# A change to a kernel

A Trainium2 kernel in raw Bass for eight cores. Each change is traced through the code before it is run; then its result is given, and at the end why.

## The inputs

From the reference program:

~~~python
kernel_name = 'mk_recurrent_d1_jaxref_1024_4e6351'
~~~

The reference program's inputs, by name, type and shape, before any split over the cores:

~~~text
L0_attn_x: float32 [2, 8192, 1024]
L0_attn_Wq: float32 [1024, 1024]
L0_attn_bq: float32 [1024]
L0_attn_Wk: float32 [1024, 1024]
L0_attn_bk: float32 [1024]
L0_attn_Wv: float32 [1024, 1024]
L0_attn_bv: float32 [1024]
L0_attn_Wo: float32 [1024, 1024]
L0_attn_bo: float32 [1024]
L0_ffn_W_fc: float32 [4096, 1024]
L0_ffn_ln_w: float32 [4096]
L0_ffn_ln_b: float32 [4096]
L0_ffn_W_proj: float32 [1024, 4096]
~~~

## The kernel

This version passes the check below. Parts that the changes do not touch are left out, as marked.

~~~python
import numpy as np
from contextlib import ExitStack
import ml_dtypes
import concourse.bass as bass
import concourse.mybir as mybir
F32 = mybir.dt.float32
BF16 = mybir.dt.bfloat16
AF = mybir.ActivationFunctionType
ALU = mybir.AluOpType
AXX = mybir.AxisListType.X
D = 1024
HP = 8
FF = 4096
HCN = FF // 128
SEQ = 8192
NG = SEQ // 512
OWN = SEQ // 4
LN_EPS = 1e-5
ABS_EPS = 1e-6
def build():
    nc = bass.Bass("TRN2", target_bir_lowering=False)
    def inp(name, shape, dt=F32):
        return nc.dram_tensor(name, shape, dt, kind="ExternalInput").ap()
    x_kv = inp("x_kv", [SEQ, D])
# ... lines 25 to 27 left out
    Wo = inp("Wo", [D, D])
    bq_c = inp("bq_c", [128, 8])
    bk_c = inp("bk_c", [128, 8])
    bv_c = inp("bv_c", [128, 8])
    bo_r = inp("bo_r", [128, D])
    WfT = inp("WfT", [HCN, 128, D])
    WpT = inp("WpT", [HCN, 128, D])
    lnw_i = inp("lnw", [128, HCN])
    lnb_i = inp("lnb", [128, HCN])
    tabk = inp("tabk", [NG, 128, 4096], BF16)
    tabq = inp("tabq", [4, 128, 4096], BF16)
    ind_i = inp("ind", [128, 128], BF16)
    mask_i = inp("mask", [128, 512], BF16)
    y = nc.dram_tensor("y", [OWN, D], F32, kind="ExternalOutput").ap()
# ... lines 42 to 48 stand in the diff
        return es.enter_context(nc.sbuf_tensor(name, shape, dt))
    S = nc.alloc_semaphore
    identb = sb("identb", [128, 128], BF16)
    ones_f = sb("ones_f", [128, 128])
    epscol = sb("epscol", [128, 1])
    ind16 = sb("ind16", [128, 128], BF16)
    masks = sb("masks", [128, 512], BF16)
    bqc = sb("bqc", [128, 8])
    bkc = sb("bkc", [128, 8])
    bvc = sb("bvc", [128, 8])
    lnwc = sb("lnwc", [128, HCN])
    lnbc = sb("lnbc", [128, HCN])
    uacc = sb("uacc", [16, 4])
    udiag = sb("udiag", [16, 16])
# ... lines 63 to 66 left out
    Q_sb = sb("Q_sb", [128, HP * OWN], BF16)
    psS = [es.enter_context(nc.psum_tensor(f"psS{i}", [128, 1024], F32)) for i in range(2)]
    pb = [es.enter_context(nc.psum_tensor(f"pb{i}", [128, 512], F32)) for i in range(4)]
    esA = ExitStack()
    sbA = lambda name, shape, dt=F32: esA.enter_context(nc.sbuf_tensor(name, shape, dt))
# ... lines 72 to 81 left out
    pbb = sbA("pbb", [128, 1024], BF16)
    kr = [sbA(f"kr{i}", [128, 1024], BF16) for i in range(2)]
    sq = [sbA(f"sq{i}", [128, 1024], BF16) for i in range(2)]
    Vst = [sbA(f"Vst{i}", [128, 8 * 4 * 192], BF16) for i in range(2)]
    gt = [sbA(f"gt{i}", [128, D]) for i in range(2)]
    gjunk = sbA("gjunk", [128, D], BF16)
    bst = sbA("bst", [128, 4 * 2 * 6])
    mv = [sbA(f"mv{i}", [128, 8]) for i in range(2)]
    lnv = sbA("lnv", [128, 4])
    rst = [sbA(f"rst{i}", [128, 4]) for i in range(2)]
    esA.close()
    esW = ExitStack()
    wfc = esW.enter_context(nc.sbuf_tensor("wfc", [128, HCN * D], BF16))
    acc1 = esW.enter_context(nc.sbuf_tensor("acc1", [128, D], F32))
# ... lines 96 to 138 stand in the diff
    q_wv = S("q_wv")
    q_wq = S("q_wq")
    q_x = [S(f"q_x{i}") for i in range(4)]
    s_bst = S("bn_stats_done")
    s_mv = S("mean_var_done")
    s_lnv = S("ln_of_var")
    s_rst = S("rstd_done")
    s_xn = S("x_normed")
    s_tr = S("x_transposed")
    s_xev = S("xnT_copied")
    s_xo = S("own_xnT_kept")
    q_xn = S("q_xn")
    q_tab = [S("q_tab0"), S("q_tab1")]
    s_k = S("qk_projected")
# ... lines 153 to 164 left out
    s_gabs = S("gabs_summed")
    s_gd = S("gamma_dve")
    s_gp = S("gamma_pe")
    s_bd = S("bound_dve")
    s_bp = S("bound_pe")
    s_ba = S("bound_act")
    q_kv = [S(f"q_kv{i}") for i in range(4)]
    s_S = S("scores")
    s_ex = S("exps")
    s_mask = S("masked")
    s_pv = S("pv")
    s_ue = S("unit_copied")
    s_nr = S("unit_norm_steps")
    q_wf = [S("q_wf0"), S("q_wf1")]
# ... lines 179 to 198 stand in the diff
    s_si = S("silu_done")
    s_wo = S("wo_done")
    s_o = S("out_steps")
    q_y = [S("q_y0"), S("q_y1")]
    KU = lambda g, p: 4 * g + 4 * (g // 4) + p
    QU = lambda s, p: 20 * s + 16 + p
    NU = 80
    NST = [16 * s + 16 for s in range(4)]
    UNITS = [(q, s) for q in range(8) for s in range(4)]
    G0 = [0]
    for q, s in UNITS:
        G0.append(G0[-1] + NST[s])
    NSTEP = G0[-1]
    STEPS = [(u, q, s, kc, max(0, kc // 4 - 4 * s)) for u, (q, s) in enumerate(UNITS) for kc in range(NST[s])]
    DIAG = [kc >= 16 * s for (u, q, s, kc, a) in STEPS]
# ... lines 214 to 229 stand in the diff
        e.wait_ge(s_vev, 8 * NG)
        e.wait_ge(s_xo, NG)
        e.wait_ge(s_gabs, 64)
        e.wait_ge(s_uk, 2 * NG)
        e.wait_ge(s_bd, 4)
        e.wait_ge(s_gd, 3)
        e.wait_ge(q_ko[0], 16 * 32)
        e.wait_ge(q_ko[1], 16 * 32)
        e.wait_ge(q_vo[0], 16 * 8)
        e.wait_ge(q_vo[1], 16 * 8)
        e.wait_ge(q_xn, 16 * 4)
# ... lines 241 to 256 stand in the diff
                e.wait_ge(s_xn, 4 * (g - 1) + sub + 1)
            r0 = 512 * g + 128 * sub
            e.dma_start(out=xt[:, sub * D:(sub + 1) * D], in_=x_kv[r0:r0 + 128, :]).then_inc(q_x[sub], 16)
        def load_tab(t):
            s, r = divmod(t, 5)
            if t >= 2:
                e.wait_ge(s_rope, 4 * (t - 1))
            src = tabq[s] if r == 4 else tabk[4 * s + r]
            e.dma_start(out=tab[t % 2][:], in_=src).then_inc(q_tab[t % 2], 16)
        def store_k(g, p):
            n = 4 * g + p
            e.wait_ge(s_rope, KU(g, p) + 1)
            e.dma_start(out=K_dram.rearrange("(r f) p c -> f p r c", f=4)[p][:, :, g * 512:(g + 1) * 512],
                        in_=kr[n % 2][:].rearrange("p (r c) -> p r c", r=2)).then_inc(q_ko[n % 2], 16)
# ... lines 271 to 283 left out
        for g in range(NG):
# ... lines 285 to 287 left out
                load_x(g + 2, 0)
                load_x(g + 2, 1)
            store_k(g, 1)
            if g + 2 < NG:
                load_x(g + 2, 2)
                load_x(g + 2, 3)
            store_k(g, 2)
            store_k(g, 3)
            if t + 2 < 20:
                load_tab(t + 2)
            e.wait_ge(s_vev, 8 * (g + 1))
            e.dma_start(out=V_dram.rearrange("q p (c v) -> p q c v", v=192)[:, :, 4 * g:4 * g + 4, :],
                        in_=Vst[g % 2][:].rearrange("p (q c v) -> p q c v", q=8, c=4)).then_inc(q_vo[g % 2], 16)
# ... lines 301 to 344 stand in the diff
        e.memset(identb[:], 0.0).then_inc(s_const, 1)
        e.wait_ge(s_const, 1)
        e.affine_select(out=identb[:], in_=identb[:], compare_op=ALU.not_equal, fill=1.0, base=0,
                        pattern=[[-1, 128]], channel_multiplier=1)
        e.memset(epscol[:], LN_EPS)
        e.memset(uacc[:], 0.0).then_inc(s_const, 1)
        wv = lambda w: w.rearrange("(c p) n -> p c n", p=128)
        wsv = lambda w: w[:].rearrange("p (c n) -> p c n", c=8)
        for p in range(4):
            e.dma_start(out=wsv(Wk_sb)[:, :, 256 * p:256 * (p + 1)],
                        in_=wv(Wk_p)[:, :, 256 * p:256 * (p + 1)]).then_inc(q_wk[p], 16)
            if p == 0:
                e.dma_start(out=wsv(Wv_sb), in_=wv(Wv)).then_inc(q_wv, 16)
        e.dma_start(out=wsv(Wq_sb), in_=wv(Wq_p)).then_inc(q_wq, 16)
        e.memset(ones_f[:], 1.0)
# ... lines 360 to 367 left out
        for g in range(NG):
            s, k = divmod(g, 4)
# ... lines 370 to 375 left out
            if k == 3:
                e.wait_ge(s_xo, 4 * (s + 1))
                e.dma_start(out=xn_dram[s], in_=xo[s % 2][:]).then_inc(q_xn, 16)
            for j in range(4 * g, 4 * g + 4):
                load_g(j)
        proj_over(e)
        def load_w(j):
            src = WfT[j] if j < 32 else WpT[j - 32]
            e.dma_start(out=wfb[j % 2][:], in_=src).then_inc(q_wf[j % 2], 16)
        e.memset(acc1[:], 0.0)
        e.memset(acc0[:], 0.0).then_inc(s_const, 1)
        load_w(0)
        load_w(1)
        for j in range(64):
            e.wait_ge(s_tern, j + 1)
            if j >= 32:
                e.dma_start(out=wp_dram[j - 32], in_=wpo[j % 2][:]).then_inc(q_wp[j % 2], 16)
# ... lines 393 to 400 stand in the diff
            w = 4 * g + sub
            e.wait_ge(s_xn, w + 1)
            if w >= 2:
                e.wait_ge(s_xev, w - 1)
            for fc in range(8):
                tr = e.transpose(tr_ps[w % 2][:, fc * 128:(fc + 1) * 128], xnb[w % 2][:, fc * 128:(fc + 1) * 128],
                                 identb[:])
            tr.then_inc(s_tr, 1)
        def project_k(g, p):
            u = KU(g, p)
            if p == 0:
                e.wait_ge(s_xev, 4 * (g + 1))
            if g == 0:
# ... lines 414 to 416 left out
            for ab, bank in ((0, kA), (1, kB)):
                for fc in range(8):
                    c = fc * D + 256 * p + 128 * ab
                    mm = e.matmul(bank, Wk_sb[:, c:c + 128], xnT[g % 2][:, fc * 512:(fc + 1) * 512],
                                  start=(fc == 0), stop=(fc == 7))
            mm.then_inc(s_k, 1)
        def project_q(s, p):
# ... lines 424 to 433 left out
            for ab in range(2):
                for fc in range(8):
                    c = fc * D + 256 * p + 128 * ab
                    mm = e.matmul(banks[ab], Wq_sb[:, c:c + 128], xo[s % 2][:, fc * 512:(fc + 1) * 512],
                                  start=(fc == 0), stop=(fc == 7))
            mm.then_inc(s_k, 1)
        def project_v(g, sub):
# ... lines 441 to 447 left out
            for fc in range(8):
                for half, bank in ((0, v0), (1, v1)):
                    mm = e.matmul(bank[:], xnT[g % 2][:, fc * 512 + sub * 128:fc * 512 + (sub + 1) * 128],
                                  Wv_sb[:, fc * D + 512 * half:fc * D + 512 * (half + 1)],
                                  start=(fc == 0), stop=(fc == 7))
            mm.then_inc(s_v, 1)
# ... lines 454 to 461 left out
        for g in range(NG):
            more = g + 1 < NG
# ... lines 464 to 468 left out
            if more:
# ... lines 470 to 474 left out
            if more:
# ... lines 476 to 478 left out
            if more:
                transpose_x(g + 1, 2)
            project_v(g, 2)
            if more:
# ... lines 483 to 500 left out
        e.matmul(pb[2][:, 0:16], ones_f[0:16, :], udiag[:], start=True, stop=True).then_inc(s_bp, 1)
        e.wait_ge(s_gd, 1)
        e.matmul(pb[3][:, 0:2], ones_f[:], gs2[:], start=True, stop=True).then_inc(s_gp, 1)
        proj_over(e)
        def scores(G):
            u, q, s, kc, a = STEPS[G]
            if G >= 2:
                e.wait_ge(s_ex, G - 1)
            if kc % 16 == 0 and kc // 16 == s:
                e.wait_ge(q_kv[s], 32 * (q + 1))
            b = psS[G % 2]
            qc = q * OWN + s * 512
            e.matmul(b[:, 128 * a:512], Ksb[0:64, 128 * kc:128 * (kc + 1)], Q_sb[0:64, qc + 128 * a:qc + 512],
                     start=True, stop=True)
            e.matmul(b[:, 512 + 128 * a:1024], Ksb[64:128, 128 * kc:128 * (kc + 1)],
                     Q_sb[64:128, qc + 128 * a:qc + 512], start=True, stop=True,
                     tile_position=(64, 0)).then_inc(s_S, 1)
        def weigh(G):
            u, q, s, kc, a = STEPS[G]
            if DIAG[G]:
                e.wait_ge(s_mask, NDIAG[G + 1])
            else:
                e.wait_ge(s_ex, G + 1)
            first, last = kc == 0, kc == NST[s] - 1
            if first and u:
                e.wait_ge(s_ue, u)
            P = Pb[G % 3]
# ... lines 528 to 586 stand in the diff
            e.wait_ge(s_mv, 4 * (g + 1))
            if g:
                e.wait_ge(s_rst, g)
            if g >= 2:
                e.wait_ge(s_xn, 4 * (g - 1))
            e.activation(out=lnv[:], in_=mv[g % 2][:].rearrange("p (s k) -> p s k", k=2)[:, :, 1], func=AF.Ln,
                         bias=epscol[:]).then_inc(s_lnv, 1)
            e.wait_ge(s_lnv, g + 1)
            e.activation(out=rst[g % 2][:], in_=lnv[:], func=AF.Exp, scale=-0.5).then_inc(s_rst, 1)
        def copy_x(g, sub):
            w = 4 * g + sub
            e.wait_ge(s_tr, w + 1)
            if sub == 0 and g >= 2:
# ... lines 600 to 602 left out
        def copy_qk(u, p, banks, bias):
# ... lines 604 to 606 left out
            for ab in range(2):
                e.activation(out=kab[u % 2][:, 512 * ab:512 * (ab + 1)], in_=banks[ab], func=AF.Identity,
                             bias=bias[:, 2 * p + ab:2 * p + ab + 1]).then_inc(s_kev, 1)
        def copy_v(g, sub):
# ... lines 611 to 614 left out
            for half, bank in ((0, v0), (1, v1)):
                dst = Vst[g % 2][:].rearrange("p (q c k d) -> p q c k d", q=8, c=4, k=3)
                e.copy(out=dst[:, 4 * half:4 * half + 4, sub, 0:3:2, :],
# ... lines 618 to 628 left out
        for g in range(NG):
            more = g + 1 < NG
            copy_qk(KU(g, 0), 0, (kA, kB), bkc)
            if more:
# ... lines 633 to 636 left out
            if more:
                copy_x(g + 1, 0)
            copy_v(g, 1)
            if more:
# ... lines 641 to 643 left out
            if more:
                copy_x(g + 1, 2)
            copy_v(g, 2)
            if more:
# ... lines 648 to 652 left out
            if g % 4 == 3:
                for p in range(4):
                    copy_qk(QU(g // 4, p), p, (kA, kB) if p % 2 == 0 else (v0[:], v1[:]), bqc)
        e.wait_ge(s_bd, 3)
        e.activation(out=bias8[:], in_=bias8[:], func=AF.Ln).then_inc(s_ba, 1)
        e.wait_ge(s_ba, 1)
        e.activation(out=bias8[:], in_=bias8[:], func=AF.Exp, scale=0.5).then_inc(s_ba, 1)
        proj_over(e)
        for G in range(NSTEP):
            u, q, s, kc, a = STEPS[G]
            e.wait_ge(s_S, G + 1)
            if G >= 3:
                e.wait_ge(s_pv, G - 2)
# ... lines 666 to 688 stand in the diff
            for sub in range(4):
                w = 4 * g + sub
                e.wait_ge(q_x[sub], 16 * (g + 1))
                if w >= 4:
                    e.wait_ge(s_mv, w - 3)
                for hf in range(2):
                    e.bn_stats(out=bst[:, 12 * sub + 6 * hf:12 * sub + 6 * hf + 6],
                               in_=xt[:, sub * D + 512 * hf:sub * D + 512 * (hf + 1)]).then_inc(s_bst, 1)
            for sub in range(4):
                w = 4 * g + sub
                e.wait_ge(s_bst, 2 * w + 2)
                if sub == 0 and g >= 2:
                    e.wait_ge(s_rst, g - 1)
                e.bn_aggr(out=mv[g % 2][:, 2 * sub:2 * sub + 2],
                          in_=bst[:, 12 * sub:12 * sub + 12]).then_inc(s_mv, 1)
        def normalise(g, sub):
# ... lines 705 to 708 left out
            e.tensor_scalar(out=xnb[w % 2][:], in0=xt[:, sub * D:(sub + 1) * D], scalar1=mv[g % 2][:, 2 * sub:2 * sub + 1],
                            scalar2=rst[g % 2][:, sub:sub + 1], op0=ALU.subtract, op1=ALU.mult).then_inc(s_xn, 1)
# ... lines 711 to 735 left out
        def rotate_q(s, p):
            rotate(QU(s, p), p, 5 * s + 4,
                   Q_sb[:].rearrange("p (k f t) -> p f k t", k=2, f=4)[:, p, :, s * 512:(s + 1) * 512])
        def max_k(g):
            e.wait_ge(s_ind, KU(g, 3) + 1)
            e.reduce_max(uacc[:, 2:3], ku[0:16, :], axis=AXX).then_inc(s_uk, 1)
            e.wait_ge(s_uk, 2 * g + 1)
            e.tensor_max(uacc[:, 0:1], uacc[:, 0:1], uacc[:, 2:3]).then_inc(s_uk, 1)
        def max_q(s):
            e.wait_ge(s_ind, QU(s, 3) + 1)
            e.reduce_max(uacc[:, 3:4], qu[0:16, :], axis=AXX).then_inc(s_uq, 1)
            e.wait_ge(s_uq, 2 * s + 1)
            e.tensor_max(uacc[:, 1:2], uacc[:, 1:2], uacc[:, 3:4]).then_inc(s_uq, 1)
        stats(0)
        for sub in range(4):
            normalise(0, sub)
        for g in range(NG):
            more = g + 1 < NG
            if more:
                stats(g + 1)
# ... lines 756 to 758 left out
            if more:
# ... lines 760 to 762 left out
            if more:
# ... lines 764 to 780 left out
        e.reduce_sum(gs2[:], gsum[:].rearrange("p (w j) -> p w j", w=2), axis=AXX).then_inc(s_gd, 1)
        e.wait_ge(s_bp, 1)
        e.reduce_max(bias8[:], pb[2][:, 0:16].rearrange("p (q h) -> p q h", h=2), axis=AXX).then_inc(s_bd, 1)
        e.wait_ge(s_gp, 1)
        e.tensor_scalar(out=thr[:, 0:2], in0=pb[3][:, 0:2], scalar1=0.5 / (D * FF), scalar2=0.5 * ABS_EPS,
                        op0=ALU.mult, op1=ALU.add).then_inc(s_gd, 1)
# ... lines 787 to 791 left out
        def ternary(j):
            w, i = j // 32, j % 2
            hc = j % 32
            e.wait_ge(q_wf[i], 16 * (j // 2 + 1))
            if j:
                e.wait_ge(s_tern, j)
            e.tensor_scalar(out=ta[:], in0=wfb[i][:], scalar1=thr[:, w:w + 1], scalar2=None, op0=ALU.is_gt)
            e.tensor_scalar(out=tb[:], in0=wfb[i][:], scalar1=thr[:, 2 + w:3 + w], scalar2=None,
                            op0=ALU.is_lt).then_inc(s_tn, 1)
            e.wait_ge(s_tn, j + 1 if w == 0 else 32 + 3 * hc + 1)
            if w == 0:
                e.tensor_sub(wfc[:, hc * D:(hc + 1) * D], ta[:], tb[:]).then_inc(s_tern, 1)
            else:
                e.tensor_sub(ta[:], ta[:], tb[:]).then_inc(s_tn, 1)
                if hc == 0:
                    e.wait_ge(s_const, 4)
                if hc >= 2:
                    e.wait_ge(q_wp[i], 16 * (hc // 2))
                e.wait_ge(s_tn, 32 + 3 * hc + 2)
                e.tensor_scalar_mul(wpo[i][:], ta[:], lnwc[:, hc:hc + 1]).then_inc(s_tn, 1)
                e.scalar_tensor_tensor(out=acc0[:], in0=ta[:], scalar=lnbc[:, hc:hc + 1], in1=acc0[:],
                                       op0=ALU.mult, op1=ALU.add)
                e.wait_ge(s_tn, 32 + 3 * hc + 3)
                e.tensor_add(acc1[:], acc1[:], wpo[i][:]).then_inc(s_tern, 1)
        def unit_copy(u):
            e.wait_ge(s_pv, G0[u + 1])
            if u:
                e.wait_ge(s_nr, 12 * u)
            e.tensor_copy(out=rs[0:64, :], in_=cA[64:128, :])
            e.tensor_copy(out=rs[64:128, :], in_=cB[0:64, :])
            e.tensor_copy(out=cx[0:64, :], in_=cA[0:64, :])
            e.tensor_copy(out=cx[64:128, :], in_=cB[64:128, :]).then_inc(s_ue, 1)
        def unit_norm(u, k):
            q, s = UNITS[u]
            c = slice(128 * k, 128 * (k + 1))
            qc = q * OWN + s * 512 + 128 * k
            n = 12 * u + 3 * k
            e.wait_ge(s_ue, u + 1)
            e.reciprocal(out=rs[:, c], in_=rs[:, c]).then_inc(s_nr, 1)
            e.wait_ge(s_nr, n + 1)
# ... lines 832 to 841 stand in the diff
                i = kc % 4
                m = masks[:, 128 * i:128 * (i + 1)].rearrange("p (h t) -> p h t", h=1).broadcast_to([128, 2, 128])
                e.tensor_mul(P, P, m).then_inc(s_mask, 1)
            if u and kc in (3, 5, 7, 9):
                unit_norm(u - 1, (kc - 3) // 2)
            if G in PREP:
                ternary(PREP[G])
# ... lines 849 to 912 stand in the diff
        block.scalar(scalar_program)
        block.vector(vector_program)
        block.gpsimd(gpsimd_program)
    es.close()
    return nc
BF = ml_dtypes.bfloat16
def kv_rows(m):
    rows = []
    for g in range(NG):
        for t in [m] + [i for i in range(4) if i != m]:
            rows.append(np.arange((4 * g + t) * 128, (4 * g + t + 1) * 128))
    return np.concatenate(rows)
def own_rows(m):
    return np.concatenate([np.arange((4 * g + m) * 128, (4 * g + m + 1) * 128) for g in range(NG)])
def eo_perm():
    i = np.arange(D // 2).reshape(4, 1, 128)
    return np.concatenate([2 * i, 2 * i + 1], axis=1).reshape(D)
def rope_tables(pos):
    i = np.arange(D // 2, dtype=np.float32)
    fc = np.power(np.float32(10000.0), -2.0 * i / np.float32(D)).astype(np.float32)
    n = len(pos) // 512
    ang = pos.astype(np.float32)[None, :] * fc[:, None]
    cs = np.stack([np.cos(ang), np.sin(ang)], axis=0).reshape(2, 4, 128, n, 512)
    return np.ascontiguousarray(cs.transpose(3, 2, 1, 0, 4)).reshape(n, 128, 4096).astype(BF)
def prep_core(inp, c):
    b, m = divmod(c, 4)
# ... lines 939 to 951 left out
    return {
        "x_kv": np.ascontiguousarray(x[b][rows]),
# ... lines 954 to 960 left out
        "bo_r": np.ascontiguousarray(np.broadcast_to(f("L0_attn_bo"), (128, D))),
        "WfT": np.ascontiguousarray(Wf.reshape(HCN, 128, 8, 128).transpose(0, 3, 2, 1)).reshape(HCN, 128, D),
        "WpT": np.ascontiguousarray(Wp.T).reshape(HCN, 128, D),
        "lnw": np.ascontiguousarray(f("L0_ffn_ln_w").reshape(HCN, 128).T),
        "lnb": np.ascontiguousarray(f("L0_ffn_ln_b").reshape(HCN, 128).T),
# ... lines 966 to 975 left out
def kernel(**inputs):
# ... lines 977 to 981 left out
    for c in range(8):
        b, m = divmod(c, 4)
        out[b][own_rows(m)] = res.results[c]["y"]
    return out
~~~

## The check

Each version is built for the chip and then run in the instruction-level simulator with its race detector on. The run must end, and the outputs must be finite and agree with the reference within bounds. A version can fail by a data race, a semaphore race, a deadlock, NaN or inf, wrong values, a read of memory that it has not written, or a refusal by the build. The simulator fills memory that was never written with NaN and refuses most reads of bytes that still belong to an earlier tile.

## Change 1, to the kernel above

~~~diff
--- before.py
+++ after.py
@@ -42,7 +42,7 @@
     K_dram = nc.dram_tensor("K_dram", [HP, 128, SEQ], BF16).ap()
     V_dram = nc.dram_tensor("V_dram", [HP, 128, 64 * 192], BF16).ap()
     xn_dram = nc.dram_tensor("xn_dram", [4, 128, 4096], BF16).ap()
-    h_dram = nc.dram_tensor("h_dram", [HCN, 128, OWN], BF16).ap()
+    z_dram = nc.dram_tensor("z_dram", [HCN, 128, OWN], F32).ap()
     wp_dram = nc.dram_tensor("wp_dram", [HCN, 128, D], BF16).ap()
     es = ExitStack()
     def sb(name, shape, dt=F32):
@@ -96,43 +96,41 @@
     acc0 = esW.enter_context(nc.sbuf_tensor("acc0", [128, D], F32))
     esB = ExitStack()
     sbB = lambda name, shape, dt=F32: esB.enter_context(nc.sbuf_tensor(name, shape, dt))
+    xn5 = [sbB(f"xn5{i}", [128, 4096], BF16) for i in range(2)]
+    zst = [sbB(f"zst{i}", [128, 512]) for i in range(4)]
+    wfb = [sbB(f"wfb{i}", [128, D]) for i in range(2)]
+    ta = sbB("ta", [128, D], BF16)
+    tb = sbB("tb", [128, D], BF16)
+    wpo = [sbB(f"wpo{i}", [128, D], BF16) for i in range(2)]
     Ksb = sbB("Ksb", [128, SEQ], BF16)
     Vsb = sbB("Vsb", [128, 64 * 192], BF16)
     Pb = [sbB(f"Pb{i}", [128, 1024], BF16) for i in range(3)]
     rs = sbB("rs", [128, 512])
     cx = sbB("cx", [128, 512])
-    wfb = [sbB(f"wfb{i}", [128, D]) for i in range(2)]
-    ta = sbB("ta", [128, D], BF16)
-    tb = sbB("tb", [128, D], BF16)
-    wpo = [sbB(f"wpo{i}", [128, D], BF16) for i in range(2)]
     esB.close()
-    esC = ExitStack()
-    sbC = lambda name, shape, dt=F32: esC.enter_context(nc.sbuf_tensor(name, shape, dt))
-    wpp = sbC("wpp", [128, HCN * D], BF16)
-    meanc = sbC("meanc", [128, 16])
-    negmu = sbC("negmu", [128, 16])
-    varc = sbC("varc", [128, 16])
-    rstdc = sbC("rstdc", [128, 16])
-    esC1 = ExitStack()
-    sbC1 = lambda name, shape, dt=F32: esC1.enter_context(nc.sbuf_tensor(name, shape, dt))
-    xn5 = [sbC1(f"xn5{i}", [128, 4096], BF16) for i in range(2)]
-    hbuf = [sbC1(f"hbuf{i}", [128, 512], BF16) for i in range(4)]
-    hsq = sbC1("hsq", [128, 512], BF16)
-    has = [sbC1(f"has{i}", [128, 512]) for i in range(2)]
-    haq = [sbC1(f"haq{i}", [128, 512]) for i in range(2)]
-    esC1.close()
-    esC.close()
-    esW.close()
     esD = ExitStack()
     sbD = lambda name, shape, dt=F32: esD.enter_context(nc.sbuf_tensor(name, shape, dt))
+    zb = [sbD(f"zb{i}", [128, D]) for i in range(3)]
     wo_sb = sbD("wo_sb", [128, 8 * D], BF16)
-    hcol = [sbD(f"hcol{i}", [128, HCN * 128], BF16) for i in range(2)]
     bob = sbD("bob", [128, D])
+    t1 = [sbD(f"t1{i}", [128, 512]) for i in range(2)]
+    hT = [sbD(f"hT{i}", [128, HCN * 256], BF16) for i in range(2)]
+    hsq = [sbD(f"hsq{i}", [128, D], BF16) for i in range(2)]
+    hs = sbD("hs", [128, D])
+    hq = sbD("hq", [128, D])
+    hs1 = sbD("hs1", [128, 256])
+    hq1 = sbD("hq1", [128, 256])
     xf = [sbD(f"xf{i}", [128, D]) for i in range(2)]
     out = [sbD(f"out{i}", [128, D]) for i in range(2)]
-    t1 = [sbD(f"t1{i}", [128, 512]) for i in range(2)]
-    gg = [sbD(f"gg{i}", [128, 512]) for i in range(2)]
+    meanc = sbD("meanc", [128, 16])
+    negmu = sbD("negmu", [128, 16])
+    varc = sbD("varc", [128, 16])
+    rstdc = sbD("rstdc", [128, 16])
     esD.close()
+    esW.close()
+    esW2 = ExitStack()
+    wpp = esW2.enter_context(nc.sbuf_tensor("wpp", [128, HCN * D], BF16))
+    esW2.close()
     s_const = S("const_by_gpsimd")
     q_const = S("q_const")
     q_wk = [S(f"q_wk{i}") for i in range(4)]
@@ -179,20 +177,24 @@
     s_tn = S("ternary_steps")
     s_tern = S("ternary_done")
     q_wp = [S("q_wp0"), S("q_wp1")]
+    q_xt = [S("q_xt0"), S("q_xt1")]
+    s_f = S("fc_done")
+    s_zc = S("fc_copied")
+    q_z = [S(f"q_z{i}") for i in range(4)]
     q_w2 = S("q_w2")
     q_wo = S("q_wo")
-    q_xt = [S("q_xt0"), S("q_xt1")]
-    s_f = S("fc_done")
+    q_bo = S("q_bo")
+    q_zb = [S(f"q_zb{i}") for i in range(3)]
     s_gelu = S("gelu_done")
-    s_hs = S("h_stat_steps")
+    s_hsq = S("h_squared")
+    s_ha = S("h_added")
+    s_hqa = S("h2_added")
+    s_hr = S("h_sums_folded")
     s_cp = S("c_rows_pe")
     s_cc = S("c_rows_copied")
     s_st = S("h_stats_pe")
     s_sd = S("h_stats_dve")
     s_sa = S("h_stats_act")
-    q_h = [S(f"q_h{i}") for i in range(4)]
-    q_bo = S("q_bo")
-    q_c = [S("q_c0"), S("q_c1")]
     q_f = [S("q_f0"), S("q_f1")]
     s_pj = S("proj_done")
     s_t = S("t_steps")
@@ -214,16 +216,22 @@
     NDIAG = [0]
     for d in DIAG:
         NDIAG.append(NDIAG[-1] + d)
-    PREP = {}
-    for q in range(8):
-        for k, (s, kc) in enumerate(((1, 2), (1, 10), (2, 2), (2, 12), (2, 22), (3, 2), (3, 16), (3, 30))):
-            PREP[G0[4 * q + s] + kc] = 8 * q + k
+    PREP = {4 + 8 * j: j for j in range(32)}
+    PREP.update({324 + 18 * j: 32 + j for j in range(32)})
+    FILL0, FILL1 = 64, 1168
+    SLOTS = [(4 - a) + 1 if FILL0 <= G < FILL1 else 0 for G, (u, q, s, kc, a) in enumerate(STEPS)]
+    FILL = [8 * 4 * HCN * sum(SLOTS[:G]) // sum(SLOTS) for G in range(NSTEP + 1)]
+    FDONE = [next(G for G in range(NSTEP) if FILL[G + 1] >= 8 * n + 8) for n in range(4 * HCN)]
+    BLOCKS_AT = {G: [n for n in range(4 * HCN) if FDONE[n] == G] for G in set(FDONE)}
+    FREE_AT = {G0[4 * q + 3] + 16 * r + 15: (q + 1, r) for q in range(7) for r in range(4)}
     tr_ps = [psS[0][:, 0:512].bitcast(BF16), psS[0][:, 512:1024].bitcast(BF16)]
     kA, kB = psS[1][:, 0:512], psS[1][:, 512:1024]
     v0, v1 = pb[0], pb[1]
     ku, qu = pb[2], pb[3]
     cA, cB = pb[0], pb[1]
-    fps = [pb[2][:, 0:512], pb[3][:, 0:512], psS[0][:, 0:512], psS[0][:, 512:1024]]
+    fps = [pb[2], pb[3]]
+    cps = [psS[0][:, 0:512], psS[0][:, 512:1024]]
+    stp = pb[0]
     wop = [psS[1][:, 0:512], psS[1][:, 512:1024]]
     def proj_over(e):
         e.wait_ge(s_ind, NU)
@@ -241,16 +249,15 @@
     def attn_over(e):
         e.wait_ge(s_pv, NSTEP)
         e.wait_ge(s_nr, 12 * 32)
+    def ffn1_over(e):
+        e.wait_ge(s_f, 4 * HCN)
+        e.wait_ge(s_zc, 4 * HCN)
+        for i in range(4):
+            e.wait_ge(q_z[i], 16 * HCN)
+    def prep_over(e):
         e.wait_ge(s_tern, 64)
         e.wait_ge(q_wp[0], 16 * 16)
         e.wait_ge(q_wp[1], 16 * 16)
-    def ffn1_over(e):
-        e.wait_ge(s_f, 4 * HCN)
-        e.wait_ge(s_hs, 3 * 4 * HCN)
-        e.wait_ge(s_sd, 4)
-        e.wait_ge(s_sa, 2)
-        for i in range(4):
-            e.wait_ge(q_h[i], 16 * HCN)
     def sync_program(e):
         def load_x(g, sub):
             if g:
@@ -301,44 +308,57 @@
             if g % 4 == 3 and t + 3 < 20:
                 load_tab(t + 3)
         proj_over(e)
-        for q in range(8):
-            for r in range(4):
-                if q:
-                    e.wait_ge(s_pv, G0[4 * (q - 1) + 3] + 16 * r + 16)
-                e.dma_start(out=Ksb[:, 2048 * r:2048 * (r + 1)],
-                            in_=K_dram[q, :, 2048 * r:2048 * (r + 1)]).then_inc(q_kv[r], 16)
-                e.dma_start(out=Vsb[:, 16 * 192 * r:16 * 192 * (r + 1)],
-                            in_=V_dram[q, :, 16 * 192 * r:16 * 192 * (r + 1)]).then_inc(q_kv[r], 16)
+        e.dma_start(out=xn5[0][:], in_=xn_dram[0]).then_inc(q_xt[0], 16)
+        e.dma_start(out=xn5[1][:], in_=xn_dram[1]).then_inc(q_xt[1], 16)
+        def load_kv(q, r):
+            e.dma_start(out=Ksb[:, 2048 * r:2048 * (r + 1)],
+                        in_=K_dram[q, :, 2048 * r:2048 * (r + 1)]).then_inc(q_kv[r], 16)
+            e.dma_start(out=Vsb[:, 16 * 192 * r:16 * 192 * (r + 1)],
+                        in_=V_dram[q, :, 16 * 192 * r:16 * 192 * (r + 1)]).then_inc(q_kv[r], 16)
+        for r in range(4):
+            load_kv(0, r)
+        for G in range(NSTEP):
+            for n in BLOCKS_AT.get(G, []):
+                tt, hc = divmod(n, HCN)
+                e.wait_ge(s_zc, n + 1)
+                e.dma_start(out=z_dram[hc, :, tt * 512:(tt + 1) * 512], in_=zst[n % 4][:]).then_inc(q_z[n % 4], 16)
+                if hc == HCN - 1 and tt + 2 < 4:
+                    e.wait_ge(s_f, n + 1)
+                    e.dma_start(out=xn5[tt % 2][:], in_=xn_dram[tt + 2]).then_inc(q_xt[tt % 2], 16)
+            if G in FREE_AT:
+                e.wait_ge(s_pv, G + 1)
+                load_kv(*FREE_AT[G])
+        ffn1_over(e)
+        prep_over(e)
+        for i in range(8):
+            e.dma_start(out=wpp[:].rearrange("p (c n) -> p c n", c=HCN)[:, 4 * i:4 * i + 4, :],
+                        in_=wp_dram.rearrange("c p n -> p c n")[:, 4 * i:4 * i + 4, :]).then_inc(q_w2, 16)
+        def load_z(k):
+            b, i = divmod(k, 8)
+            if k >= 3:
+                e.wait_ge(s_gelu, k - 2)
+            e.dma_start(out=zb[k % 3][:].rearrange("p (c t) -> p c t", c=4),
+                        in_=z_dram.rearrange("c p t -> p c t")[:, 4 * i:4 * i + 4, 256 * b:256 * (b + 1)]
+                        ).then_inc(q_zb[k % 3], 16)
+        def load_xf(tc):
+            if tc >= 2:
+                e.wait_ge(s_o, 8 * (tc - 1))
+            e.dma_start(out=xf[tc % 2][:], in_=x_kv[tc * 512:tc * 512 + 128, :]).then_inc(q_f[tc % 2], 16)
+        for k in range(3):
+            load_z(k)
         attn_over(e)
-        for tt in range(4):
-            if tt < 2:
-                e.dma_start(out=xn5[tt][:], in_=xn_dram[tt]).then_inc(q_xt[tt], 16)
-        e.dma_start(out=wpp[:].rearrange("p (c n) -> p c n", c=HCN),
-                    in_=wp_dram.rearrange("c p n -> p c n")).then_inc(q_w2, 16)
-        for n in range(4 * HCN):
-            tt, hc = divmod(n, HCN)
-            e.wait_ge(s_gelu, n + 1)
-            e.dma_start(out=h_dram[hc, :, tt * 512:(tt + 1) * 512], in_=hbuf[n % 4][:]).then_inc(q_h[n % 4], 16)
-            if hc == HCN - 1 and tt + 2 < 4:
-                e.wait_ge(s_f, n + 1)
-                e.dma_start(out=xn5[tt % 2][:], in_=xn_dram[tt + 2]).then_inc(q_xt[tt % 2], 16)
-        ffn1_over(e)
-        def load_tok(tc):
-            if tc >= 2:
-                e.wait_ge(s_pj, 2 * (tc - 1))
-            e.dma_start(out=hcol[tc % 2][:].rearrange("p (c t) -> p c t", c=HCN),
-                        in_=h_dram[:, :, tc * 128:(tc + 1) * 128].rearrange("c p t -> p c t")).then_inc(q_c[tc % 2], 16)
-            if tc >= 2:
-                e.wait_ge(s_o, 6 * (tc - 1))
-            e.dma_start(out=xf[tc % 2][:], in_=x_kv[tc * 512:tc * 512 + 128, :]).then_inc(q_f[tc % 2], 16)
-        load_tok(0)
-        e.dma_start(out=bob[:], in_=bo_r).then_inc(q_bo, 16)
-        load_tok(1)
+        load_xf(0)
+        load_xf(1)
+        for k in range(3, 8):
+            load_z(k)
         for tc in range(16):
-            e.wait_ge(s_o, 6 * (tc + 1))
+            if tc < 14:
+                for k in range(8 + 4 * tc, 12 + 4 * tc):
+                    load_z(k)
+            e.wait_ge(s_o, 8 * (tc + 1))
             e.dma_start(out=y[tc * 128:(tc + 1) * 128, :], in_=out[tc % 2][:]).then_inc(q_y[tc % 2], 16)
             if tc + 2 < 16:
-                load_tok(tc + 2)
+                load_xf(tc + 2)
         e.wait_ge(q_y[0], 16 * 8)
         e.wait_ge(q_y[1], 16 * 8)
     def gpsimd_program(e):
@@ -393,8 +413,21 @@
             if j + 2 < 64:
                 load_w(j + 2)
         ffn1_over(e)
+        prep_over(e)
         e.dma_start(out=wo_sb[:].rearrange("p (c n) -> p c n", c=8),
                     in_=Wo.rearrange("(c p) n -> p c n", p=128)).then_inc(q_wo, 16)
+        e.dma_start(out=bob[:], in_=bo_r).then_inc(q_bo, 16)
+        e.wait_ge(s_pv, NSTEP)
+        for k in range(64):
+            b = k // 8
+            e.wait_ge(s_hsq, k + 1)
+            if k % 8 == 0:
+                if b:
+                    e.wait_ge(s_hr, 2 * b)
+                e.tensor_copy(out=hq[:], in_=hsq[k % 2][:]).then_inc(s_hqa, 1)
+            else:
+                e.wait_ge(s_hqa, k)
+                e.tensor_add(hq[:], hq[:], hsq[k % 2][:]).then_inc(s_hqa, 1)
     def tensor_program(e):
         e.wait_ge(s_const, 2)
         def transpose_x(g, sub):
@@ -528,59 +561,82 @@
             e.matmul(cA[:, 128 * a:512], Vsb[:, 192 * kc:192 * kc + 128], P[:, 128 * a:512], start=first, stop=last)
             e.matmul(cB[:, 128 * a:512], Vsb[:, 192 * kc + 64:192 * kc + 192], P[:, 512 + 128 * a:1024],
                      start=first, stop=last).then_inc(s_pv, 1)
+        def ffn_in(k):
+            n, fc = divmod(k, 8)
+            tt, hc = divmod(n, HCN)
+            if fc == 0:
+                if hc == 0:
+                    e.wait_ge(q_xt[tt % 2], 16 * (tt // 2 + 1))
+                if tt == 0:
+                    e.wait_ge(s_tern, hc + 1)
+                if n >= 2:
+                    e.wait_ge(s_zc, n - 1)
+            mm = e.matmul(fps[n % 2][:], wfc[:, hc * D + fc * 128:hc * D + (fc + 1) * 128],
+                          xn5[tt % 2][:, fc * 512:(fc + 1) * 512], start=(fc == 0), stop=(fc == 7))
+            if fc == 7:
+                mm.then_inc(s_f, 1)
         for G in range(NSTEP + 2):
             if G < NSTEP:
                 scores(G)
+                for k in range(FILL[G], FILL[G + 1]):
+                    ffn_in(k)
             if G >= 2:
                 weigh(G - 2)
-        attn_over(e)
+        e.wait_ge(s_ex, NSTEP)
+        prep_over(e)
         for i, a in enumerate((acc1, acc1, acc0, acc0)):
-            e.matmul(fps[i], ones_f[:], a[:, 512 * (i % 2):512 * (i % 2) + 512], start=True, stop=True).then_inc(s_cp, 1)
-        def stats(tt):
-            e.wait_ge(s_hs, 3 * HCN * (tt + 1))
-            for k in range(4):
-                e.matmul(pb[0][:, 4 * tt + k:4 * tt + k + 1], has[tt % 2][:, 128 * k:128 * (k + 1)], ones_f[:, 0:1],
+            if i >= 2:
+                e.wait_ge(s_cc, i - 1)
+            e.matmul(cps[i % 2], ones_f[:], a[:, 512 * (i % 2):512 * (i % 2) + 512],
+                     start=True, stop=True).then_inc(s_cp, 1)
+        def out_proj(k):
+            tc, half = divmod(k, 2)
+            if k == 0:
+                e.wait_ge(q_wo, 16)
+            if k % 8 == 0:
+                e.wait_ge(s_nr, 12 * (28 + tc // 4 + 1))
+            if k >= 2:
+                e.wait_ge(s_o, 4 * (k - 2) + 2)
+            for cc in range(8):
+                mm = e.matmul(wop[half], Q_sb[:, cc * OWN + tc * 128:cc * OWN + (tc + 1) * 128],
+                              wo_sb[:, cc * D + half * 512:cc * D + (half + 1) * 512],
+                              start=(cc == 0), stop=(cc == 7))
+            mm.then_inc(s_wo, 1)
+        def ffn_out(k):
+            tc, half = divmod(k, 2)
+            b = tc // 2
+            if k == 0:
+                e.wait_ge(q_w2, 16 * 8)
+                e.wait_ge(s_zc, 4 * HCN)
+            if k >= 2:
+                e.wait_ge(s_t, 2 * k - 3)
+            for hc in range(HCN):
+                if k % 4 == 0 and hc % 4 == 0:
+                    e.wait_ge(s_gelu, 8 * b + hc // 4 + 1)
+                c = hc * 256 + (tc % 2) * 128
+                mm = e.matmul(fps[half][:], hT[b % 2][:, c:c + 128],
+                              wpp[:, hc * D + half * 512:hc * D + (half + 1) * 512],
+                              start=(hc == 0), stop=(hc == HCN - 1))
+            mm.then_inc(s_pj, 1)
+        def stats(b):
+            e.wait_ge(s_hr, 2 * (b + 1))
+            if b == 0:
+                e.wait_ge(s_ue, 32)
+            else:
+                e.wait_ge(s_sd, 4 * b)
+            for t in range(2):
+                e.matmul(stp[:, 2 * b + t:2 * b + t + 1], hs1[:, 128 * t:128 * (t + 1)], ones_f[:, 0:1],
                          start=True, stop=True)
-                mm = e.matmul(pb[1][:, 4 * tt + k:4 * tt + k + 1], haq[tt % 2][:, 128 * k:128 * (k + 1)],
-                              ones_f[:, 0:1], start=True, stop=True)
+                mm = e.matmul(stp[:, 16 + 2 * b + t:17 + 2 * b + t], hq1[:, 128 * t:128 * (t + 1)], ones_f[:, 0:1],
+                              start=True, stop=True)
             mm.then_inc(s_st, 1)
-        for n in range(4 * HCN):
-            tt, hc = divmod(n, HCN)
-            if hc == 0:
-                e.wait_ge(q_xt[tt % 2], 16 * (tt // 2 + 1))
-            if n < 4:
-                e.wait_ge(s_cc, n + 1)
-            else:
-                e.wait_ge(s_gelu, n - 3)
-            for fc in range(8):
-                mm = e.matmul(fps[n % 4], wfc[:, hc * D + fc * 128:hc * D + (fc + 1) * 128],
-                              xn5[tt % 2][:, fc * 512:(fc + 1) * 512], start=(fc == 0), stop=(fc == 7))
-            mm.then_inc(s_f, 1)
-            if tt and hc == 3:
-                stats(tt - 1)
-        stats(3)
-        ffn1_over(e)
-        e.wait_ge(q_w2, 16)
         for tc in range(16):
-            e.wait_ge(q_c[tc % 2], 16 * (tc // 2 + 1))
-            for half in range(2):
-                k = 2 * tc + half
-                if k >= 2:
-                    e.wait_ge(s_t, 2 * k - 3)
-                for hc in range(HCN):
-                    mm = e.matmul(fps[half], hcol[tc % 2][:, hc * 128:(hc + 1) * 128],
-                                  wpp[:, hc * D + half * 512:hc * D + (half + 1) * 512],
-                                  start=(hc == 0), stop=(hc == HCN - 1))
-                mm.then_inc(s_pj, 1)
-                if k == 0:
-                    e.wait_ge(q_wo, 16)
-                if k >= 2:
-                    e.wait_ge(s_o, 3 * (k - 2) + 1)
-                for cc in range(8):
-                    mm = e.matmul(wop[half], Q_sb[:, cc * OWN + tc * 128:cc * OWN + (tc + 1) * 128],
-                                  wo_sb[:, cc * D + half * 512:cc * D + (half + 1) * 512],
-                                  start=(cc == 0), stop=(cc == 7))
-                mm.then_inc(s_wo, 1)
+            out_proj(2 * tc)
+            out_proj(2 * tc + 1)
+            ffn_out(2 * tc)
+            if tc % 2 == 0:
+                stats(tc // 2)
+            ffn_out(2 * tc + 1)
     def scalar_program(e):
         e.wait_ge(s_const, 2)
         def rstd(g):
@@ -666,23 +722,56 @@
             e.activation(out=Pb[G % 3][:].rearrange("p (h t) -> p h t", h=2)[:, :, 128 * a:512],
                          in_=psS[G % 2][:].rearrange("p (h t) -> p h t", h=2)[:, :, 128 * a:512],
                          func=AF.Exp, scale=0.125, bias=bias8[:, q:q + 1]).then_inc(s_ex, 1)
-        attn_over(e)
-        for n in range(4 * HCN):
-            e.wait_ge(s_f, n + 1)
-            if n >= 4:
-                e.wait_ge(q_h[n % 4], 16 * (n // 4))
-                e.wait_ge(s_hs, 3 * (n - 3))
-            e.activation(out=hbuf[n % 4][:], in_=fps[n % 4], func=AF.Gelu).then_inc(s_gelu, 1)
-        e.wait_ge(s_sd, 4)
-        e.activation(out=varc[:], in_=varc[:], func=AF.Ln, bias=epscol[:]).then_inc(s_sa, 1)
-        e.wait_ge(s_sa, 1)
-        e.activation(out=rstdc[:], in_=varc[:], func=AF.Exp, scale=-0.5).then_inc(s_sa, 1)
-        ffn1_over(e)
-        for k in range(32):
+        def gelu(k):
+            b, i = divmod(k, 8)
+            h = hT[b % 2][:, 1024 * i:1024 * (i + 1)]
+            e.wait_ge(q_zb[k % 3], 16 * (k // 3 + 1))
+            if i == 0 and b >= 2:
+                e.wait_ge(s_pj, 4 * (b - 1))
+                e.wait_ge(s_ha, 8 * (b - 1))
+            e.activation(out=h, in_=zb[k % 3][:], func=AF.Gelu).then_inc(s_gelu, 1)
+            if k == 0:
+                e.wait_ge(s_pv, NSTEP)
+            if k >= 2:
+                e.wait_ge(s_hqa, k - 1)
+            e.wait_ge(s_gelu, k + 1)
+            e.activation(out=hsq[k % 2][:], in_=h, func=AF.Square).then_inc(s_hsq, 1)
+        def rstd_h(b):
+            e.wait_ge(s_sd, 4 * (b + 1))
+            e.activation(out=varc[:, 2 * b:2 * b + 2], in_=varc[:, 2 * b:2 * b + 2], func=AF.Ln,
+                         bias=epscol[:]).then_inc(s_sa, 1)
+            e.wait_ge(s_sa, 2 * b + 1)
+            e.activation(out=rstdc[:, 2 * b:2 * b + 2], in_=varc[:, 2 * b:2 * b + 2], func=AF.Exp,
+                         scale=-0.5).then_inc(s_sa, 1)
+        def gate(k):
+            tc, half = divmod(k, 2)
             e.wait_ge(s_t, 2 * k + 2)
-            if k >= 2:
-                e.wait_ge(s_o, 3 * (k - 2) + 2)
-            e.activation(out=gg[k % 2][:], in_=t1[k % 2][:], func=AF.Silu).then_inc(s_si, 1)
+            if half == 0 and tc >= 2:
+                e.wait_ge(q_y[tc % 2], 16 * (tc // 2))
+            e.activation(out=out[tc % 2][:, 512 * half:512 * (half + 1)], in_=t1[k % 2][:], func=AF.Tanh,
+                         scale=0.5).then_inc(s_si, 1)
+        for k in range(8):
+            gelu(k)
+        e.wait_ge(s_nr, 12 * 32)
+        for b in range(8):
+            more = b + 1 < 8
+            if more:
+                gelu(8 * b + 8)
+                gelu(8 * b + 9)
+            rstd_h(b)
+            if more:
+                gelu(8 * b + 10)
+                gelu(8 * b + 11)
+            gate(4 * b)
+            if more:
+                gelu(8 * b + 12)
+                gelu(8 * b + 13)
+            gate(4 * b + 1)
+            if more:
+                gelu(8 * b + 14)
+                gelu(8 * b + 15)
+            gate(4 * b + 2)
+            gate(4 * b + 3)
     def vector_program(e):
         e.wait_ge(s_const, 2)
         def stats(g):
@@ -832,10 +921,17 @@
             e.tensor_mul(cx[:, c], cx[:, c], rs[:, c]).then_inc(s_nr, 1)
             e.wait_ge(s_nr, n + 2)
             e.tensor_scalar_add(Q_sb[:, qc:qc + 128], cx[:, c], bvc[:, q:q + 1]).then_inc(s_nr, 1)
+        def ffn_copy(n):
+            e.wait_ge(s_f, n + 1)
+            if n >= 4:
+                e.wait_ge(q_z[n % 4], 16 * (n // 4))
+            e.tensor_copy(out=zst[n % 4][:], in_=fps[n % 2][:]).then_inc(s_zc, 1)
         for G in range(NSTEP):
             u, q, s, kc, a = STEPS[G]
             if kc == 0 and u:
                 unit_copy(u - 1)
+            for n in BLOCKS_AT.get(G, []):
+                ffn_copy(n)
             if DIAG[G]:
                 e.wait_ge(s_ex, G + 1)
                 P = Pb[G % 3][:].rearrange("p (h t) -> p h t", h=2)[:, :, 128 * a:128 * (a + 1)]
@@ -849,64 +945,96 @@
         unit_copy(31)
         for k in range(4):
             unit_norm(31, k)
-        attn_over(e)
         for i, d in enumerate((acc1, acc1, acc0, acc0)):
             e.wait_ge(s_cp, i + 1)
-            e.tensor_copy(out=d[:, 512 * (i % 2):512 * (i % 2) + 512], in_=fps[i]).then_inc(s_cc, 1)
-        for n in range(4 * HCN):
-            tt, hc = divmod(n, HCN)
-            e.wait_ge(s_gelu, n + 1)
-            if n:
-                e.wait_ge(s_hs, 3 * n)
-            if hc == 0 and tt >= 2:
-                e.wait_ge(s_st, tt - 1)
-            h, hs, hq = hbuf[n % 4], has[tt % 2], haq[tt % 2]
-            e.tensor_mul(hsq[:], h[:], h[:]).then_inc(s_hs, 1)
-            if hc == 0:
-                e.tensor_copy(out=hs[:], in_=h[:]).then_inc(s_hs, 1)
-                e.wait_ge(s_hs, 3 * n + 1)
-                e.tensor_copy(out=hq[:], in_=hsq[:]).then_inc(s_hs, 1)
+            e.tensor_copy(out=d[:, 512 * (i % 2):512 * (i % 2) + 512], in_=cps[i % 2]).then_inc(s_cc, 1)
+        e.wait_ge(q_bo, 16)
+        def add_h(k):
+            b, i = divmod(k, 8)
+            h = hT[b % 2][:, 1024 * i:1024 * (i + 1)]
+            e.wait_ge(s_gelu, k + 1)
+            if i == 0:
+                if b:
+                    e.wait_ge(s_hr, 2 * b)
+                e.tensor_copy(out=hs[:], in_=h).then_inc(s_ha, 1)
             else:
-                e.tensor_add(hs[:], hs[:], h[:]).then_inc(s_hs, 1)
-                e.wait_ge(s_hs, 3 * n + 1)
-                e.tensor_add(hq[:], hq[:], hsq[:]).then_inc(s_hs, 1)
-        e.wait_ge(s_st, 4)
-        e.tensor_scalar_mul(meanc[:], pb[0][:, 0:16], 1.0 / FF).then_inc(s_sd, 1)
-        e.wait_ge(s_sd, 1)
-        e.tensor_scalar_mul(negmu[:], meanc[:], -1.0).then_inc(s_sd, 1)
-        e.tensor_mul(meanc[:], meanc[:], meanc[:]).then_inc(s_sd, 1)
-        e.wait_ge(s_sd, 3)
-        e.scalar_tensor_tensor(out=varc[:], in0=pb[1][:, 0:16], scalar=1.0 / FF, in1=meanc[:],
-                               op0=ALU.mult, op1=ALU.subtract).then_inc(s_sd, 1)
-        ffn1_over(e)
-        e.wait_ge(q_bo, 16)
+                e.wait_ge(s_ha, k)
+                e.tensor_add(hs[:], hs[:], h).then_inc(s_ha, 1)
+        def fold(b):
+            e.wait_ge(s_ha, 8 * (b + 1))
+            if b:
+                e.wait_ge(s_st, b)
+            e.reduce_sum(hs1[:], hs[:].rearrange("p (c t) -> p t c", c=4), axis=AXX).then_inc(s_hr, 1)
+            e.wait_ge(s_hqa, 8 * (b + 1))
+            e.reduce_sum(hq1[:], hq[:].rearrange("p (c t) -> p t c", c=4), axis=AXX).then_inc(s_hr, 1)
+        def h_stats(b):
+            c = slice(2 * b, 2 * b + 2)
+            e.wait_ge(s_st, b + 1)
+            e.tensor_scalar_mul(meanc[:, c], stp[:, 2 * b:2 * b + 2], 1.0 / FF).then_inc(s_sd, 1)
+            e.wait_ge(s_sd, 4 * b + 1)
+            e.tensor_scalar_mul(negmu[:, c], meanc[:, c], -1.0).then_inc(s_sd, 1)
+            e.tensor_mul(meanc[:, c], meanc[:, c], meanc[:, c]).then_inc(s_sd, 1)
+            e.wait_ge(s_sd, 4 * b + 3)
+            e.scalar_tensor_tensor(out=varc[:, c], in0=stp[:, 16 + 2 * b:18 + 2 * b], scalar=1.0 / FF,
+                                   in1=meanc[:, c], op0=ALU.mult, op1=ALU.subtract).then_inc(s_sd, 1)
         def gate_in(k):
             tc, half = divmod(k, 2)
             c = slice(512 * half, 512 * (half + 1))
+            t = t1[k % 2]
             e.wait_ge(s_pj, k + 1)
+            if k % 4 == 0:
+                e.wait_ge(s_sa, 2 * (tc // 2 + 1))
             if k >= 2:
-                e.wait_ge(s_si, k - 1)
-            e.scalar_tensor_tensor(out=t1[k % 2][:], in0=acc1[:, c], scalar=negmu[:, tc:tc + 1], in1=fps[half],
+                e.wait_ge(s_o, 4 * (k - 1))
+            e.scalar_tensor_tensor(out=t[:], in0=acc1[:, c], scalar=negmu[:, tc:tc + 1], in1=fps[half][:],
                                    op0=ALU.mult, op1=ALU.add).then_inc(s_t, 1)
             e.wait_ge(s_t, 2 * k + 1)
-            e.scalar_tensor_tensor(out=t1[k % 2][:], in0=t1[k % 2][:], scalar=rstdc[:, tc:tc + 1], in1=acc0[:, c],
+            e.scalar_tensor_tensor(out=t[:], in0=t[:], scalar=rstdc[:, tc:tc + 1], in1=acc0[:, c],
                                    op0=ALU.mult, op1=ALU.add).then_inc(s_t, 1)
-        for k in range(32):
+        def gate_out(k):
             tc, half = divmod(k, 2)
             c = slice(512 * half, 512 * (half + 1))
-            o = out[tc % 2]
-            gate_in(k)
+            o, t = out[tc % 2], t1[k % 2]
+            e.wait_ge(s_si, k + 1)
+            e.scalar_tensor_tensor(out=o[:, c], in0=o[:, c], scalar=1.0, in1=t[:],
+                                   op0=ALU.add, op1=ALU.mult).then_inc(s_o, 1)
             e.wait_ge(s_wo, k + 1)
-            if half == 0 and tc >= 2:
-                e.wait_ge(q_y[tc % 2], 16 * (tc // 2))
-            e.tensor_add(o[:, c], wop[half], bob[:, c]).then_inc(s_o, 1)
-            e.wait_ge(s_si, k + 1)
-            e.wait_ge(s_o, 3 * k + 1)
-            e.tensor_mul(o[:, c], o[:, c], gg[k % 2][:]).then_inc(s_o, 1)
-            e.wait_ge(s_o, 3 * k + 2)
+            e.wait_ge(s_o, 4 * k + 1)
+            e.tensor_add(t[:], wop[half], bob[:, c]).then_inc(s_o, 1)
+            e.wait_ge(s_o, 4 * k + 2)
+            e.tensor_mul(o[:, c], o[:, c], t[:]).then_inc(s_o, 1)
             if half == 0:
                 e.wait_ge(q_f[tc % 2], 16 * (tc // 2 + 1))
-            e.tensor_add(o[:, c], o[:, c], xf[tc % 2][:, c]).then_inc(s_o, 1)
+            e.wait_ge(s_o, 4 * k + 3)
+            e.scalar_tensor_tensor(out=o[:, c], in0=o[:, c], scalar=0.5, in1=xf[tc % 2][:, c],
+                                   op0=ALU.mult, op1=ALU.add).then_inc(s_o, 1)
+        for k in range(8):
+            add_h(k)
+        fold(0)
+        for b in range(8):
+            more = b + 1 < 8
+            if more:
+                add_h(8 * b + 8)
+                add_h(8 * b + 9)
+            h_stats(b)
+            if more:
+                add_h(8 * b + 10)
+                add_h(8 * b + 11)
+            gate_in(4 * b)
+            if more:
+                add_h(8 * b + 12)
+                add_h(8 * b + 13)
+            gate_out(4 * b)
+            gate_in(4 * b + 1)
+            if more:
+                add_h(8 * b + 14)
+                add_h(8 * b + 15)
+                fold(b + 1)
+            gate_out(4 * b + 1)
+            gate_in(4 * b + 2)
+            gate_out(4 * b + 2)
+            gate_in(4 * b + 3)
+            gate_out(4 * b + 3)
     with nc.Block() as block:
         block.sync(sync_program)
         block.tensor(tensor_program)
~~~

### Trace

1. Hunks in order.
- DRAM: `h_dram` becomes `z_dram` (F32).
- SBUF: `xn5`, `zst`, `wfb`, `ta`, `tb`, `wpo` lead group B. Group C goes. Group D now sits above `wfc`, `acc1`, `acc0`, and `wpp` takes the place of `wfc`.
- Semaphores: `s_zc`, `q_z`, `q_zb`, `s_hsq`, `s_ha`, `s_hqa`, `s_hr` are added; `s_hs`, `q_h`, `q_c` are removed.
- Schedule: `PREP`, `SLOTS`, `FILL`, `FDONE`, `BLOCKS_AT`, `FREE_AT`; `fps` is now `pb[2]`, `pb[3]`; `cps`, `stp`.
- Sync: K/V loads are interleaved with z stores; then `load_z`, `load_xf`, y stores.
- GpSimd: `bob` load and `hq` sums.
- Tensor: `ffn_in` inside attention; then `out_proj`, `ffn_out`, `stats`.
- Scalar: `gelu`, `rstd_h`, `gate`. Vector: `ffn_copy`, `add_h`, `fold`, `h_stats`, `gate_in`, `gate_out`.

2. Space per partition. W is 65536+4096+4096 = 73728 bytes. D is zb 12288, wo_sb 16384, bob 4096, t1 4096, hT 32768, hsq 4096, hs and hq 8192, hs1 and hq1 2048, xf 8192, out 8192 and four 64-byte columns, 100608 in all. The printed persistent part is about 35252. The sum is about 209588, plus four unprinted lines that appear to hold small columns. The Trainium skill's SBUF page gives about 208 KiB usable (212992), so about 3.4 KB is left. It probably fits; the unprinted lines keep this from being exact.

3. Overlays of D on B, in KiB from the group's start.
- zb 0–12 lies on xn5. wo_sb 12–28 lies on xn5[1], zst and wfb[0]; bob lies on wfb[1], t1 on ta and tb.
- hT[0] 36–52 lies on wpo 36–40 and Ksb 40–56. hT[1], hsq, hs and hq lie on Ksb and Vsb. hs1 and hq1 lie on Pb0; xf lies on Pb1, Pb2, rs and cx.
- Could `gelu(0)` write live bytes, since it precedes `e.wait_ge(s_pv, NSTEP)`? It writes 36–38, which is wpo[0]. Its `q_zb` wait follows sync's `prep_over(e)`, which waits for all `q_wp`. The Ksb bytes come only at i=2, after the `s_pv` wait.
- xf is loaded after `attn_over(e)`. wpp is loaded after `ffn1_over`, so `s_f` 128 has closed all reads of wfc.

4. Fill schedule. One q has 224+480 = 704 slots, eight have 5632. Before G=64 there are 272, from 1168 on 512, so the sum is 4848. A block takes 37.9 slots, about 7.6 off-diagonal steps.
- Does `e.wait_ge(s_tern, hc + 1)` stall for ever? Block 0 starts at G=64 and PREP puts ternary 0 at 4. Block 9 starts near 137 against 76; block 31 near 330 against 252. Vector at those earlier steps needs scores, weights and fc blocks that Tensor has already issued.
- Block n waits `s_zc` n-1, so copy n-2, about seven steps earlier at least. A `unit_copy` in front of that copy needs Tensor's loop G0+1 at most, which is also earlier. This closes.
- `ffn_copy(n)` waits for store n-4, some 30 steps back on sync; sync's `FREE_AT` waits there need only older weights. The first trip, n=4, waits `q_z[0]` 16; the last, n=127, waits `q_z[3]` 496. Both are supplied.
- K/V: `FREE_AT` waits `s_pv` G+1 with G at the last use of chunk r in unit s=3, and the next use waits `q_kv`.

5. PSUM. Blocks alternate pb[2] and pb[3], and reuse waits for the copy two blocks back. `cps` on psS[0] follows `e.wait_ge(s_ex, NSTEP)`, and its reuse waits `s_cc` i-1. `wop` on psS[1] is covered by the same `s_ex` wait. `stp` on pb[0] waits `s_ue` 32, so cA has been read, and later waits `s_sd` 4b.

6. Tail, first trips. Sync issues loads 0–2, then xf, then loads 3–7, each waiting `s_gelu` k-2. Scalar runs gelu 0–7. The squares are paced by `s_hqa`, which GpSimd supplies: for k=1..7 it waits its own `s_hqa` k, and at k=8 it waits `s_hr` 2. Vector runs add_h 0–7 and `fold(0)`, so `s_hr` is 2. Tensor runs out_proj 0 and 1, ffn_out 0, `stats(0)`, ffn_out 1, and then holds in out_proj(2) on `s_o` 2. All of this is reachable.

7. Sync's y loop at tc=0: `for k in range(8 + 4 * tc, 12 + 4 * tc)` issues loads 8, 9, 10, 11. Load 11 waits `s_gelu` 9, which gelu(8) gives. Then comes `e.wait_ge(s_o, 8 * (tc + 1))`, that is `s_o` ≥ 8. Loads 12–15 belong to tc=1, behind this wait. Can `s_o` reach 8 without load 12?

8. `s_o` grows by 4 per `gate_out`, so 8 needs `gate_out(0)` and `gate_out(1)`. Vector's b=0 body is: add_h 8, 9; h_stats(0); add_h 10, 11; gate_in(0); `add_h(8 * b + 12)`; add_h 13; only then `gate_out(4 * b)`. add_h(12) holds at `e.wait_ge(s_gelu, k + 1)`, that is 13.

9. Scalar's b=0 body is gelu 8, 9; rstd_h(0); gelu 10, 11; gate(0); gelu(12). gate(0) needs `s_t` 2, which gate_in(0) gives before Vector holds. gelu(12) waits `q_zb[0]` for 16*(12//3+1) = 80. The loads on zb[0] so far are 0, 3, 6 and 9, which give 64. The fifth is load 12.

10. Does anything else increment `q_zb[0]` or `s_gelu`? `q_zb` is incremented only in sync's `load_z`, and `s_gelu` only in `gelu`. GpSimd's tail loads only `wo_sb` and `bob`. So sync waits for `s_o` 8 at value 0, Vector waits for `s_gelu` 13 at 12, and Scalar waits for `q_zb[0]` 80 at 64. Tensor waits for `s_o` 2 in out_proj(2), and GpSimd for `s_hsq` 13. The cycle is closed and does not depend on timing.

11. Rest of the tail. hT reuse waits `s_pj` 4(b-1) and `s_ha` 8(b-1), which cover block b-2. `out` reuse waits `q_y`. t1 reuse waits `s_o` 4(k-1), the end of gate_out(k-2)'s successor count, so the earlier use is over. Mixed bf16 and F32 adds on GpSimd touch SBUF only.

12. Weighing. Steps 2 to 5 show no fault in the attention part, though the space sum leaves a small doubt. The tail holds a certain circular wait in the first y trip: z loads 12–15 are issued only after `s_o` 8, while Vector needs gelu(12) before its first `gate_out`. The forecast is a hang after attention, with no row of y stored.

Verdict before the run: it deadlocks (chance of passing: 2 in 100).

### Result

The version deadlocked.

~~~text
DeadlockException: Deadlock detected!
simulate(): machine quiescent with 5 timeline(s) still parked — deadlock:
  Core 0: SP waits for DVE, DVE waits for ACT, ACT waits for SP.
  Core 0: SP is stuck at I-783 (EventSemaphore, just before kernel.py:359): out_steps (Sem191) is 0 and must be >= 8. DVE I-24566 (TensorScalarPtr, kernel.py:999) would add 1, but comes 7 instructions after I-24559, where DVE is stuck; 127 more instructions would add to it.
  Core 0: DVE is stuck at I-24559 (EventSemaphore, just before kernel.py:962): gelu_done (Sem175) is 12 and must be >= 13. ACT I-19614 (Activation, kernel.py:732) would add 1, but comes 1 instruction after I-19613, where ACT is stuck; 51 more instructions would add to it.
  Core 0: ACT is stuck at I-19613 (EventSemaphore, just before kernel.py:732): q_zb0 (Sem172) is 64 and must be >= 80. SP I-788 (DMACopy, kernel.py:340) would add 16, but comes 5 instructions after I-783, where SP is stuck; 17 more instructions would add to it.
  Core 0: PL is stuck at I-25673 (EventSemaphore, just before kernel.py:430): h_squared (Sem176) is 12 and must be >= 13. ACT I-19617 (Activation, kernel.py:738) would add 1, but comes 4 instructions after I-19613, where ACT is stuck; 51 more instructions would add to it.
  Core 0: PE is stuck at I-13378 (EventSemaphore, just before kernel.py:601): out_steps (Sem191) is 0 and must be >= 2. DVE I-24566 (TensorScalarPtr, kernel.py:999) would add 1, but comes 7 instructions after I-24559, where DVE is stuck; 127 more instructions would add to it.
~~~

## Trying a fix

Steps 7 to 10 found this. SP holds at `out_steps` 0 of 8, DVE at `gelu_done` 12 of 13, ACT at `q_zb0` 64 of 80; PL and PE follow. The repair is to issue z loads 12 to 15, and likewise every block's second four, before the even y wait.

~~~diff
--- before.py
+++ after.py
@@ -353,6 +353,6 @@
             load_z(k)
         for tc in range(16):
-            if tc < 14:
-                for k in range(8 + 4 * tc, 12 + 4 * tc):
+            if tc < 14 and tc % 2 == 0:
+                for k in range(8 + 4 * tc, 16 + 4 * tc):
                     load_z(k)
             e.wait_ge(s_o, 8 * (tc + 1))
~~~

At tc = 2b sync now issues loads 8b+8 to 8b+15. The last waits `s_gelu` 8b+13, which needs `gate(4b)` and only the y stores and xf loads issued earlier. Seven even trips of eight loads still end at 63, and no buffer moves. The other tail waits close when followed for general b. A race or wrong value in the tail that the hang hid is the remaining risk, and a small one. Chance of passing: 89 in 100.

The patched version passed the check.

The run confirms that with eight loads in each even trip up to tc = 12 the tail ends and the outputs agree; the patched version was not run on a chip. The patch cures the fault and gives up no overlap: the even y store already needed `s_gelu` 8b+16 through `add_h(8b+15)`. "every block's second four" is too wide: block 0's loads 4 to 7 were already ahead. Moving Vector's `gate_out` and Scalar's `gate` ahead of the later z blocks is another place, untried.

## Why change 1 failed

The deciding rule shows in the message, which places load 12 behind the instruction where SP is stuck: a queue's instructions after an unsatisfied wait are not issued. Before the change, `load_tok(tc + 2)` also followed the y wait, but nothing that `s_o` 6*(tc+1) needed consumed that load. A chip would likely hang too, since the Trainium skill's hang page lists unsatisfiable semaphore waits as a cause; not run on a chip.

The trace in hindsight. The forecast was right. Steps 7 to 10 decided it, and the message confirms their values.

Step 11 rested on a loose count: `s_o` 4(k-1) is the end of `gate_out(k-2)` itself, not of a "successor count".

Step 2 leaned on four left-out lines; the program reached simulation, so the space doubt is settled. The failing run reached the tail, so attention did not hang, but it did not compare values. The patched version leaves the attention code as it is and its outputs agree with the reference.

To carry over. When a queue that prefetches input also stores results behind a wait, count, at each store wait, the last load issued before it against the highest load that must be consumed, by the awaited engine or by any engine that it waits for, before the awaited count is reached.
